# A change to a kernel

A Trainium2 kernel in raw Bass. Each change is traced through the code before it is run; then its result is given, and at the end why.

## The inputs

From the reference program:

~~~python
kernel_name = 'mk_adj_resnorm_d4_adj_r2_d854c2'
~~~

The reference program's inputs, by name, type and shape:

~~~text
x: float32 [64, 128, 256]
adj: int32 [128, 128]
L0_gnn_W: float32 [256, 256]
L0_gnn_a_src: float32 [256]
L0_gnn_a_dst: float32 [256]
L1_gnn_Wq: float32 [256, 256]
L1_gnn_bq: float32 [256]
L1_gnn_Wk: float32 [256, 256]
L1_gnn_bk: float32 [256]
L1_gnn_Wv: float32 [256, 256]
L1_gnn_bv: float32 [256]
L1_gnn_Wo: float32 [256, 256]
L1_gnn_bo: float32 [256]
L2_gnn_W_heads: float32 [4, 256, 256]
L2_gnn_a_heads: float32 [4, 512]
L2_gnn_W_out: float32 [1024, 256]
L2_gnn_a_out: float32 [512]
L2_gnn_w1: float32 [256, 256]
L2_gnn_b1: float32 [256]
L2_gnn_w2: float32 [256, 256]
L2_gnn_b2: float32 [256]
L2_gnn_ln_gamma: float32 [256]
L2_gnn_ln_beta: float32 [256]
L3_gnn_W: float32 [256, 512]
L3_gnn_b: float32 [256]
~~~

## The kernel

This version passes the check below. Parts that the changes do not touch are left out, as marked.

~~~python
from contextlib import ExitStack
import numpy as np
import concourse.bass as bass
from concourse import mybir
F32 = mybir.dt.float32
F32R = mybir.dt.float32r
I32 = mybir.dt.int32
BF16 = mybir.dt.bfloat16
ALU = mybir.AluOpType
ACT = mybir.ActivationFunctionType
AX = mybir.AxisListType.X
P = 128
D = 256
C = D // P
G = 2
H1 = 8
DH = D // H1
R = P // DH
H2 = 4
MASK = -1.0e9
EPS = 1e-5
SLOPE0, SLOPE2 = 0.2, 0.01
STACK = 16 * 3 * R
SCALE = 1.0 / float(np.sqrt(DH))
_COLS = [("W0", C * (D + 2)), ("Wq", C * D), ("Wk", C * D), ("Wv", C * D), ("Wo", C * D),
         ("Wh", H2 * C * D), ("Wout", H2 * C * (D + 2)), ("w1", C * D), ("w2", C * D),
         ("W3", C * 2 * D), ("Wa", C * P), ("adjT", P)]
OFF = {}
WTOT = 0
for _n, _w in _COLS:
# ... lines 31 to 40 stand in the diff
    B = x_n.shape[0]
    NG = B // G
    xn_v = x_n.rearrange("(g b) n d -> g n b d", b=G)
    out_v = out.rearrange("(g b) n d -> g n b d", b=G)
    with ExitStack() as ctx:
        def sb(name, shape, dt=F32):
            return ctx.enter_context(nc.sbuf_tensor(name, shape, dt))
        def sem(name):
            return ctx.enter_context(nc.semaphore(name))
        ps = ctx.enter_context(nc.psum_tensor("ps", [P, 8, 512], F32))
        w_hi = sb("w_hi", [P, WTOT], F32R)
        w_lo = sb("w_lo", [P, WTOT], F32R)
        rowsb = sb("rowsb", [P, len(_ROWS), D])
        colsb = sb("colsb", [P, 4, C])
        ident = sb("ident", [P, P])
# ... lines 56 to 83 left out
        BQ, BK, BV, B1 = range(4)
        xn = sb("xn", [P, G, D])
# ... lines 86 to 92 left out
        xr = sb("xr", [P, G, D])
        xT = sb("xT_hi", [P, C, G * P], F32R), sb("xT_lo", [P, C, G * P], F32R)
        wh = sb("wh_hi", [P, G, D], F32R), sb("wh_lo", [P, G, D], F32R)
        val = sb("val_hi", [P, G, D], F32R), sb("val_lo", [P, G, D], F32R)
        x1T_ = tuple(t[:].rearrange("p g d -> p (g d)").rearrange("p (c n) -> p c n", c=C) for t in wh)
        qq = xT
        kk = sb("k_hi", [P, C, G * P], F32R), sb("k_lo", [P, C, G * P], F32R)
        x2n = sb("x2n", [P, G, D])
        qs = sb("q_stack", [3 * DH, R, C, G * P], F32R)
        ks = sb("k_stack", [3 * DH, R, C, G * P], F32R)
        oT = sb("oT_hi", [P, C, G * P], F32R), sb("oT_lo", [P, C, G * P], F32R)
# ... lines 104 to 108 left out
        f_bn, f_mv, f_rs = sb("f_bn", [P, 2, G, 6]), sb("f_mv", [P, 2, G, 2]), sb("f_rs", [P, 2, G])
        f_ve, f_sh = sb("f_ve", [P, 2, G]), sb("f_sh", [P, 2, G])
        xb = sb("xb", [P, G, D])
        x2 = sb("x2_hi", [P, G, D], F32R), sb("x2_lo", [P, G, D], F32R)
# ... lines 113 to 115 left out
        p2 = sb("p2_hi", [P, G, H2 * P], F32R), sb("p2_lo", [P, G, H2 * P], F32R)
        hT = sb("hT_hi", [P, H2, C, G * P], F32R), sb("hT_lo", [P, H2, C, G * P], F32R)
        wh3 = sb("wh3_hi", [P, G, D], F32R), sb("wh3_lo", [P, G, D], F32R)
        cT = sb("cT_hi", [P, C, G * P], F32R), sb("cT_lo", [P, C, G * P], F32R)
        ec3 = sb("ec3", [P, G, 2])
        ob = sb("ob", [P, G, D])
# ... lines 122 to 127 left out
        b_bn, b_mv, b_rs = sb("b_bn", [P, 3, G, 6]), sb("b_mv", [P, 3, G, 2]), sb("b_rs", [P, 3, G])
        b_ve, b_sh = sb("b_ve", [P, 3, G]), sb("b_sh", [P, 3, G])
        names = """prep_dma prep prep_w prep_id x_in xt_in xt_hi xt_lo wh_ps wh_hi wh_lo ec0
            z0_ps g0_m g0_d g0_t g0_w g0_p g0_r p0_ps p0_hi p0_lo av0_ps
            y0 n0_st n0_mv n0_rs x1 x1T_ps x1T_hi x1T_lo xr q_ps q_hi q_lo k_ps k_hi k_lo v_ps v_hi v_lo
            q_stack k_stack s_ps smax sneg s_p s_rec0 s_rec s_pn p1_ps p1_hi p1_lo o_ps o_hi o_lo wo_ps
            y1 n1_st n1_mv n1_rs x2
            x2T_ps x2T_hi x2T_lo x2_hi x2_lo xb er_ps eT ec_ps ec2 z2_ps g2_m g2_d g2_t g2_w g2_p g2_r g2_pn
            p2_ps p2_hi p2_lo g_ps g_hi g_lo h_ps h_e h_e1 h_f h_hi h_lo wh3_ps wh3_hi wh3_lo ec3
            z3_ps g3_m g3_d g3_t g3_w g3_p g3_r p3_ps p3_hi p3_lo av3_ps o3_e o3_e1 o3
            oT_ps oT_hi oT_lo ob f1_ps hid_hi hid_f hid_lo f2_ps y2 n2_st n2_mv n2_rs n2 n2g y3
            n3_st n3_mv n3_rs x3 x3T_ps x3T_hi x3T_lo x3d mm_ps x3m mj_hi mj_lo am_ps
            y4 n4_st n4_mv n4_rs x4 out""".split()
        S = {n: sem("s_" + n) for n in names}
# ... lines 142 to 145 left out
        def part(pair, *idx):
            return pair[0][idx], pair[1][idx]
# ... lines 148 to 152 left out
        def first(i):
            return type(i) is int and i == 0
# ... lines 155 to 170 left out
        def _(sp):
# ... lines 172 to 176 left out
            def load_xt(i):
                if not first(i):
                    sp.wait_ge(S["p0_ps"], i)
                sp.dma_start(xt[:].rearrange("p c n -> p (c n)"), x_t[i]).then_inc(S["xt_in"], 16)
            def load_x(i):
                if not first(i):
                    sp.wait_ge(S["xr"], i)
                    sp.wait_ge(S["x1T_ps"], i)
                sp.dma_start(xn[:], xn_v[i]).then_inc(S["x_in"], 16)
            def stack(i):
                if not first(i):
                    sp.wait_ge(S["s_ps"], 4 * i)
                for name, pair, dst, order in (("q", qq, qs, (0, 0, 1)), ("k", kk, ks, (0, 1, 0))):
                    sp.wait_ge(S[name + "_hi"], C * (i + 1))
                    sp.wait_ge(S[name + "_lo"], C * (i + 1))
                    for j, which in enumerate(order):
                        for r in range(R):
                            sp.dma_start(f(dst[DH * j:DH * (j + 1), r]), f(pair[which][DH * r:DH * (r + 1)])) \
                              .then_inc(S[name + "_stack"], 16)
            def store(i):
                sp.wait_ge(S["x4"], G * (i + 1))
                sp.dma_start(out_v[i], ob[:]).then_inc(S["out"], 16)
# ... lines 199 to 213 left out
        def _(pool):
# ... lines 215 to 230 left out
            def x0(i):
                pool.wait_ge(S["xt_hi"], i + 1)
                nc.gpsimd.tensor_tensor(xT[1][:], xt[:], f(xT[0][:]), ALU.subtract).then_inc(S["xt_lo"], 1)
            def n0(i):
                rsqrt(i, "n0", f_mv[:, 0], f_ve[:, 0], f_rs[:, 0], f_sh[:, 0])
            def x1_plus(i):
                pool.wait_ge(S["x1"], G * (i + 1))
                if not first(i):
                    pool.wait_ge(S["y1"], i)
                nc.gpsimd.tensor_tensor(xr[:], xn[:], row["bo"], ALU.add).then_inc(S["xr"], 1)
            def norm_probs(u):
                def fn(i):
                    pool.wait_ge(S["s_p"], R * (4 * i + u + 1))
                    pool.wait_ge(S["s_rec"], 4 * i + u + 1)
                    nc.gpsimd.tensor_tensor(sm[:, u % 2], sm[:, u % 2], s1rec[:, u % 2].unsqueeze(2).to_broadcast([P, R, P]),
                                            ALU.mult).then_inc(S["s_pn"], 1)
                return fn
            def n1(i):
                rsqrt(i, "n1", f_mv[:, 1], f_ve[:, 1], f_rs[:, 1], f_sh[:, 1])
            def x2_plus(i):
                nc.gpsimd.tensor_tensor(xb[:], x2n[:], row["beta"], ALU.add).then_inc(S["xb"], 1)
            def x2T(i):
                pool.wait_ge(S["x2_hi"], i + 1)
                nc.gpsimd.tensor_tensor(x2[1][:], x2n[:], f(x2[0][:]), ALU.subtract).then_inc(S["x2_lo"], 1)
            def g2c(i):
                for b in range(G):
                    pool.wait_ge(S["g2_p"], H2 * (G * i + b + 1))
                    pool.wait_ge(S["g2_r"], G * i + b + 1)
                    nc.gpsimd.tensor_tensor(t2[:, b], t2[:, b], b_small[:, 7, b].unsqueeze(2).to_broadcast([P, H2, P]),
                                            ALU.mult).then_inc(S["g2_pn"], 1)
            def h_low(h):
                def fn(i):
                    pool.wait_ge(S["h_hi"], H2 * i + h + 1)
                    nc.gpsimd.tensor_tensor(hT[1][:, h], he[:, h % 2].rearrange("p (c n) -> p c n", c=C), f(hT[0][:, h]),
                                            ALU.subtract).then_inc(S["h_lo"], 1)
                return fn
            def oT_(i):
                pool.wait_ge(S["oT_ps"], i + 1)
# ... lines 269 to 274 stand in the diff
                nc.gpsimd.tensor_tensor(ob[:], ob[:], xb[:], ALU.add).then_inc(S["y3"], 1)
            def n3(i):
                rsqrt(i, "n3", b_mv[:, 1], b_ve[:, 1], b_rs[:, 1], b_sh[:, 1])
            def x3T(i):
                pool.wait_ge(S["x3"], G * (i + 1))
                nc.gpsimd.tensor_tensor(x3d[:], ob[:], row["b3"], ALU.add).then_inc(S["x3d"], 1)
# ... lines 281 to 297 stand in the diff
                for k in range(T):
                    nc.scalar.activation(t[:, k], m[:, k], ACT.Identity, bias=small(5)[:, k:k + 1], scale=slope) \
                      .then_inc(S[n + "_t"], 1)
            def exps(i, n, small, m, t, T, b=0, G_=1):
                for k in range(T):
                    act.wait_ge(S[n + "_w"], T * (G_ * i + b) + k + 1)
                    nc.scalar.activation(t[:, k], m[:, k], ACT.Exp, accum_out=small(6)[:, k:k + 1]) \
                      .then_inc(S[n + "_p"], 1)
            s0 = lambda j: f_small[:, j]
            s3 = lambda j: c_small[:, j]
            def wh_(i):
                whh(i, "wh", wh, 0)
            def g0b(i):
                scaled(i, "g0", s0, m0, t0, SLOPE0, G)
            def g0c(i):
                exps(i, "g0", s0, m0, t0, G)
            def pt0(i):
                if not first(i):
                    act.wait_ge(S["k_stack"], STACK * i)
                high("p0_hi", i + 1, p0[0], ps[:, 1, 0:G * P].rearrange("p (g n) -> p g n", g=G), "p0_ps")
            def x1T(i):
                high("x1T_hi", i + 1, x1T_[0], ps[:, 1, :].rearrange("p (c n) -> p c n", c=C), "x1T_ps")
            def qk(i):
                for n, pair, bank, bias in (("q", qq, 0, BQ), ("k", kk, 1, BK)):
                    for t in range(C):
                        high(n + "_hi", C * (i + 1), pair[0][:, t], ps[:, bank, t * G * P:(t + 1) * G * P], n + "_ps",
# ... lines 324 to 326 left out
            def probs(u):
                def fn(i):
                    act.wait_ge(S["sneg"], 4 * i + u + 1)
                    for r in range(R):
                        nc.scalar.activation(sm[:, u % 2, r], ps[:, 2 + u % 2, r * P:(r + 1) * P], ACT.Exp, bias=s1neg[:, u % 2, r:r + 1],
                                             scale=SCALE, accum_out=s1sum[:, u % 2, r:r + 1]).then_inc(S["s_p"], 1)
                return fn
            def probsT(u):
                def fn(i):
                    high("p1_hi", 4 * i + u + 1, pT[0][:, u % 2], ps[:, 2 + u % 2, :], "p1_ps")
                return fn
            def heads_out(t):
                def fn(i):
                    act.wait_ge(S["o_ps"], 4 * i + G * (t + 1))
                    for r in range(R):
                        q = slice(DH * r, DH * (r + 1))
                        nc.scalar.activation(oT[0][q, t].rearrange("p (g n) -> p g n", g=G), ps[q, 2:2 + G, r * P:(r + 1) * P],
                                             ACT.Identity, bias=colsb[q, BV, t:t + 1]).then_inc(S["o_hi"], 1)
                return fn
            def normed(n, name, dst, rs, shift):
                def fn(i):
                    act.wait_ge(S[n + "_rs"], 4 * (i + 1))
                    for b in range(G):
                        nc.scalar.activation(dst[:, b], dst[:, b], ACT.Identity, bias=shift[:, b:b + 1], scale=rs[:, b:b + 1]) \
                          .then_inc(S[name], 1)
                return fn
            def x2T(i):
                act.wait_ge(S["x2"], G * (i + 1))
                nc.scalar.activation(x2[0][:], x2n[:], ACT.Identity).then_inc(S["x2_hi"], 1)
                high("x2T_hi", i + 1, bT[0][:].rearrange("p c n -> p (c n)"), ps[:, 4, :], "x2T_ps")
            def g2b(i):
                for b in range(G):
                    scaled(i, "g2", lambda j: b_small[:, j, b], m2[:, b], t2[:, b], SLOPE2, H2, b, G)
            def g2c(i):
                for b in range(G):
                    exps(i, "g2", lambda j: b_small[:, j, b], m2[:, b], t2[:, b], H2, b, G)
# ... lines 363 to 384 stand in the diff
                exps(i, "g3", s3, m3, t3, G)
            def pt3(i):
                high("p3_hi", i + 1, p3[0], ps[:, 7, 0:G * P].rearrange("p (g n) -> p g n", g=G), "p3_ps")
            def av3(i):
                act.wait_ge(S["out"], 16 * (i + 1))
                act.wait_ge(S["g3_r"], i + 1)
                for b in range(G):
                    high("o3_e", G * (i + 1), ob[:, b], ps[:, 6, b * D:(b + 1) * D], "av3_ps", ACT.Exp,
                         scale=c_small[:, 7, b:b + 1])
            def oT_(i):
                high("oT_hi", i + 1, cT[0][:].rearrange("p c n -> p (c n)"), ps[:, 7, :], "oT_ps")
            def f1(i):
                for t in range(C):
                    high("hid_hi", C * (i + 1), hid[0][:, t], ps[:, 6, t * G * P:(t + 1) * G * P], "f1_ps", ACT.Relu,
                         bias=colsb[:, B1, t:t + 1])
            def x3T(i):
                high("x3T_hi", i + 1, cT[0][:].rearrange("p c n -> p (c n)"), ps[:, 6, :], "x3T_ps")
            def mm(i):
                for b in range(G):
# ... lines 404 to 417 stand in the diff
            V = nc.vector
            dve.wait_ge(S["prep_dma"], 16 * 8)
            chain = [0]
            def link(ins):
                chain[0] += 1
                ins.then_inc(S["prep_w"], 1)
                dve.wait_ge(S["prep_w"], chain[0])
            rows0 = m2[:].rearrange("p g h n -> p (g h n)"), t2[:].rearrange("p g h n -> p (g h n)"), he[:].rearrange("p g n -> p (g n)")
            def att(k):
                per = G * H2 * P // D
                return rows0[k // per][:, (k % per) * D:(k % per + 1) * D]
            scr = sm[:, 0].rearrange("p r n -> p (r n)")[:, 0:D]
            raw0, rawo = view(w_raw, "W0", C, D + 2), view(w_raw, "Wout", H2 * C, D + 2)
            rawh, rawa = view(w_raw, "Wh", H2, C, D), view(w_raw, "Wa", C, P)
            def product(weight, k, dst):
# ... lines 433 to 443 left out
            link(V.tensor_copy(adj_f[:], adj_i[:]))
            link(V.tensor_scalar(mask[:], adj_f[:], 0.0, MASK, ALU.is_equal, ALU.mult))
            link(V.tensor_scalar(mask2[:], adj_f[:], 0.0, MASK, ALU.is_le, ALU.mult))
            link(V.reduce_sum(deg[:], adj_f[:], axis=AX))
            link(V.tensor_reduce(valid[:, 0:1], mask[:], AX, ALU.max))
            link(V.tensor_scalar(valid[:, 1:2], valid[:, 0:1], 0.0, None, ALU.is_equal))
            link(V.reciprocal(valid[:, 0:1], valid[:, 1:2]))
            link(V.tensor_tensor(valid[:, 2:3], valid[:, 0:1], valid[:, 1:2], ALU.mult))
            link(V.tensor_scalar(rowsb[:, 4], rowsb[:, 4], deg[:], None, ALU.mult))
            link(V.tensor_copy(w_hi[:], w_raw[:]))
            link(V.tensor_tensor(w_lo[:], w_raw[:], f(w_hi[:]), ALU.subtract))
            dve.wait_ge(S["prep_id"], 5)
            link(V.tensor_copy(ident_b[:], ident[:]))
            V.tensor_copy(mask_r[:], mask[:].unsqueeze(1).to_broadcast([P, R, P])).then_inc(S["prep"], 1)
# ... lines 458 to 468 stand in the diff
                dve.wait_ge(S[n + "_m"], k + 1)
                V.tensor_reduce(small(1), m, AX, ALU.max).then_inc(S[n + "_d"], 1)
                dve.wait_ge(S[n + "_d"], 5 * k + 1)
                V.tensor_tensor(small(2), es, small(1), ALU.add).then_inc(S[n + "_d"], 1)
                dve.wait_ge(S[n + "_d"], 5 * k + 2)
                V.scalar_tensor_tensor(small(3), small(2), slope, small(2), ALU.mult, ALU.max).then_inc(S[n + "_d"], 1)
                dve.wait_ge(S[n + "_d"], 5 * k + 3)
                V.tensor_tensor(small(4), es, small(3), ALU.subtract).then_inc(S[n + "_d"], 1)
                V.scalar_tensor_tensor(small(5), es, slope, small(3), ALU.mult, ALU.subtract).then_inc(S[n + "_d"], 1)
            def larger(k, n, small, m, t, T):
                dve.wait_ge(S[n + "_d"], 5 * k + 5)
                for j in range(T):
                    dve.wait_ge(S[n + "_t"], T * k + j + 1)
                    V.scalar_tensor_tensor(m[:, j], m[:, j], small(4)[:, j:j + 1], t[:, j], ALU.add, ALU.max) \
# ... lines 483 to 492 left out
            def x0(i):
                dve.wait_ge(S["xt_in"], 16 * (i + 1))
                if not first(i):
                    dve.wait_ge(S["q_stack"], STACK * i)
                V.tensor_copy(xT[0][:], xt[:]).then_inc(S["xt_hi"], 1)
            def wh_(i):
                edge_columns(i, "wh", ec0, wh, 0, "ec0")
            def g0a(i):
# ... lines 501 to 504 left out
            def g0b(i):
                larger(i, "g0", s0, m0, t0, G)
            def g0c(i):
# ... lines 508 to 511 left out
            def pt0(i):
                low("p0_lo", i + 1, p0[1], ps[:, 1, 0:G * P].rearrange("p (g n) -> p g n", g=G), p0[0], "p0_hi")
            def av0(i):
# ... lines 515 to 517 left out
                for b in range(G):
                    V.scalar_tensor_tensor(xn[:, b], ps[:, 0, b * D:(b + 1) * D], s0(7)[:, b:b + 1], xn[:, b], ALU.mult, ALU.add) \
                     .then_inc(S["y0"], 1)
            def n0(i):
                dve.wait_ge(S["y0"], G * (i + 1))
                stats(i, "n0", xn, f_bn[:, 0], f_mv[:, 0])
            def x1T(i):
                low("x1T_lo", i + 1, x1T_[1], ps[:, 1, :].rearrange("p (c n) -> p c n", c=C), x1T_[0], "x1T_hi")
            def qk(i):
                for n, pair, bank, bias in (("q", qq, 0, BQ), ("k", kk, 1, BK)):
                    dve.wait_ge(S[n + "_hi"], C * (i + 1))
                    for t in range(C):
                        V.scalar_tensor_tensor(pair[1][:, t], ps[:, bank, t * G * P:(t + 1) * G * P],
                                               colsb[:, bias, t:t + 1], f(pair[0][:, t]), ALU.add, ALU.subtract) \
                         .then_inc(S[n + "_lo"], 1)
            def v(i):
                low("v_lo", i + 1, val[1][:].rearrange("p g d -> p (g d)"), ps[:, 0, :],
                    val[0][:].rearrange("p g d -> p (g d)"), "v_hi")
            def scores(u):
                def fn(i):
                    w = u % 2
                    dve.wait_ge(S["s_ps"], 4 * i + u + 1)
                    V.tensor_reduce(s1max[:, w], ps[:, 2 + w, :].rearrange("p (r n) -> p r n", r=R), AX, ALU.max) \
                     .then_inc(S["smax"], 1)
                    dve.wait_ge(S["smax"], 4 * i + u + 1)
                    V.tensor_scalar(s1neg[:, w], s1max[:, w], -SCALE, None, ALU.mult).then_inc(S["sneg"], 1)
                return fn
            def sums(u):
                def fn(i):
                    w = u % 2
                    dve.wait_ge(S["s_p"], R * (4 * i + u + 1))
# ... lines 549 to 554 stand in the diff
                def fn(i):
                    for r in range(R):
                        q = slice(DH * r, DH * (r + 1))
                        dve.wait_ge(S["o_hi"], C * R * i + R * t + r + 1)
                        V.scalar_tensor_tensor(oT[1][q, t].rearrange("p (g n) -> p g n", g=G), ps[q, 2:2 + G, r * P:(r + 1) * P],
                                               colsb[q, BV, t:t + 1], f(oT[0][q, t].rearrange("p (g n) -> p g n", g=G)),
                                               ALU.add, ALU.subtract).then_inc(S["o_lo"], 1)
                return fn
            def wo(i):
                dve.wait_ge(S["wo_ps"], i + 1)
                dve.wait_ge(S["xr"], i + 1)
                if not first(i):
                    dve.wait_ge(S["xb"], i)
                V.tensor_tensor(x2n[:].rearrange("p g d -> p (g d)"), ps[:, 2, :], xr[:].rearrange("p g d -> p (g d)"), ALU.add) \
                 .then_inc(S["y1"], 1)
            def n1(i):
                dve.wait_ge(S["y1"], i + 1)
                stats(i, "n1", x2n, f_bn[:, 1], f_mv[:, 1])
            def x2T(i):
                low("x2T_lo", i + 1, bT[1][:].rearrange("p c n -> p (c n)"), ps[:, 4, :],
                    bT[0][:].rearrange("p c n -> p (c n)"), "x2T_hi")
# ... lines 576 to 581 stand in the diff
                dve.wait_ge(S["ec2"], i + 1)
                for b in range(G):
                    dve.wait_ge(S["z2_ps"], G * i + b + 1)
                    front_of_softmax(G * i + b, "g2", lambda j: b_small[:, j, b],
                                     ps[:, 4 + b, :].rearrange("p (h n) -> p h n", h=H2), mask2, m2[:, b],
                                     ec2[:, b, 0:H2], SLOPE2, H2)
            def g2b(i):
                for b in range(G):
                    larger(G * i + b, "g2", lambda j: b_small[:, j, b], m2[:, b], t2[:, b], H2)
            def g2c(i):
                for b in range(G):
                    dve.wait_ge(S["g2_p"], H2 * (G * i + b + 1))
                    V.reciprocal(b_small[:, 7, b], b_small[:, 6, b]).then_inc(S["g2_r"], 1)
# ... lines 595 to 605 stand in the diff
                    dve.wait_ge(S["h_e"], k)
                    V.tensor_scalar(he[:, h % 2], he[:, h % 2], 1.0, -1.0, ALU.min, ALU.add).then_inc(S["h_e1"], 1)
                    dve.wait_ge(S["h_e1"], k)
# ... lines 609 to 616 stand in the diff
                front_of_softmax(i, "g3", s3, ps[:, 6, 0:G * P].rearrange("p (g n) -> p g n", g=G), mask2, m3,
                                 ec3[:, :, 0], SLOPE2, G)
            def g3b(i):
                larger(i, "g3", s3, m3, t3, G)
            def g3c(i):
                dve.wait_ge(S["g3_p"], G * (i + 1))
                V.reciprocal(s3(7), s3(6)).then_inc(S["g3_r"], 1)
            def pt3(i):
                low("p3_lo", i + 1, p3[1], ps[:, 7, 0:G * P].rearrange("p (g n) -> p g n", g=G), p3[0], "p3_hi")
            def av3(i):
                dve.wait_ge(S["g3_r"], i + 1)
                dve.wait_ge(S["o3_e"], G * (i + 1))
                V.tensor_scalar(ob[:], ob[:], 1.0, -1.0, ALU.min, ALU.add).then_inc(S["o3_e1"], 1)
                dve.wait_ge(S["o3_e1"], i + 1)
                for b in range(G):
                    V.scalar_tensor_tensor(ob[:, b], ps[:, 6, b * D:(b + 1) * D], s3(7)[:, b:b + 1], ob[:, b], ALU.mult, ALU.max) \
                     .then_inc(S["o3"], 1)
            def oT_(i):
                low("oT_lo", i + 1, cT[1][:].rearrange("p c n -> p (c n)"), ps[:, 7, :],
                    cT[0][:].rearrange("p c n -> p (c n)"), "oT_hi")
            def f1(i):
                dve.wait_ge(S["hid_hi"], C * (i + 1))
                for t in range(C):
                    V.tensor_scalar(hidf[:, t], ps[:, 6, t * G * P:(t + 1) * G * P], colsb[:, B1, t:t + 1], 0.0,
# ... lines 641 to 644 left out
            def f2(i):
                dve.wait_ge(S["f2_ps"], i + 1)
                dve.wait_ge(S["ob"], i + 1)
                V.tensor_tensor(ob[:].rearrange("p g d -> p (g d)"), ps[:, 7, :], ob[:].rearrange("p g d -> p (g d)"), ALU.add) \
                 .then_inc(S["y2"], 1)
            def n2(i):
                dve.wait_ge(S["y2"], i + 1)
                stats(i, "n2", ob, b_bn[:, 0], b_mv[:, 0])
            def n3(i):
                dve.wait_ge(S["y3"], i + 1)
                stats(i, "n3", ob, b_bn[:, 1], b_mv[:, 1])
            def x3T(i):
                low("x3T_lo", i + 1, cT[1][:].rearrange("p c n -> p (c n)"), ps[:, 6, :],
                    cT[0][:].rearrange("p c n -> p (c n)"), "x3T_hi")
            def mm(i):
                dve.wait_ge(S["x3d"], i + 1)
                for b in range(G):
                    dve.wait_ge(S["mj_hi"], G * i + b + 1)
                    V.scalar_tensor_tensor(x3d[:, b], ps[:, 6 + b, 0:D], deg[:], x3d[:, b], ALU.mult, ALU.add) \
                     .then_inc(S["x3m"], 1)
                    low("mj_lo", G * i + b + 1, mj[1][:, b], ps[:, 6 + b, D:2 * D], mj[0][:, b], "mj_hi")
            def am(i):
                dve.wait_ge(S["x3m"], G * (i + 1))
                dve.wait_ge(S["am_ps"], i + 1)
                V.tensor_tensor(ob[:].rearrange("p g d -> p (g d)"), ps[:, 6, :], x3d[:].rearrange("p g d -> p (g d)"), ALU.add) \
                 .then_inc(S["y4"], 1)
            def n4(i):
                dve.wait_ge(S["y4"], i + 1)
                stats(i, "n4", ob, b_bn[:, 2], b_mv[:, 2])
# ... lines 674 to 683 stand in the diff
        def _(pe):
            T_ = nc.tensor
            pe.wait_ge(S["prep"], 1)
            def transposes(src, bank):
                for b in range(G):
                    for c in range(C):
                        last = T_.transpose(ps[:, bank, (c * G + b) * P:(c * G + b + 1) * P], src[:, b, c * P:(c + 1) * P], ident[:])
                return last
            def natural(bank, off, width, xt_, b, w, stop_chunks=C):
                for c in range(C):
                    last = three(pe, ps[:, bank, off:off + width], part(xt_, ALL, c, node(b)), part(w, ALL, c, slice(0, width)),
                                 c == 0, c == C - 1)
                return last
            def transposed(bank, t, w, xt_):
                for c in range(C):
# ... lines 699 to 707 left out
            def g0a(i):
# ... lines 709 to 712 left out
            def pt0(i):
# ... lines 714 to 717 left out
            def av0(i):
                pe.wait_ge(S["p0_lo"], i + 1)
                pe.wait_ge(S["wh_lo"], G * (i + 1))
                for b in range(G):
                    three(pe, ps[:, 0, b * D:(b + 1) * D], part(p0, ALL, b), part(wh, ALL, b), True, True).then_inc(S["av0_ps"], 1)
            def x1T(i):
                pe.wait_ge(S["x1"], G * (i + 1))
                transposes(xn, 1).then_inc(S["x1T_ps"], 1)
            def qk(i):
# ... lines 727 to 734 left out
            def scores(u):
                t, b = divmod(u, G)
                def fn(i):
                    if u == 0:
                        pe.wait_ge(S["q_stack"], STACK * (i + 1))
                        pe.wait_ge(S["k_stack"], STACK * (i + 1))
                    elif u >= 2:
                        pe.wait_ge(S["o_lo"], C * R * i + R)
                    T_.matmul(ps[:, 2 + u % 2, :], ident_b[:], mask_r[:].rearrange("p r n -> p (r n)"), start=True, stop=False)
                    for r in range(R):
                        last = T_.matmul(ps[:, 2 + u % 2, r * P:(r + 1) * P], qs[:, r, t, node(b)], ks[:, r, t, node(b)],
                                         start=False, stop=r == R - 1)
                    last.then_inc(S["s_ps"], 1)
                return fn
            def probsT(u):
                t, b = divmod(u, G)
                def fn(i):
                    pe.wait_ge(S["s_pn"], 4 * i + u + 1)
                    for r in range(R):
                        last = T_.transpose(ps[:, 2 + b, r * P:(r + 1) * P], sm[:, u % 2, r], ident[:])
                    last.then_inc(S["p1_ps"], 1)
                return fn
            def heads(t):
                def fn(i):
                    pe.wait_ge(S["v_lo"], i + 1)
                    for b in range(G):
                        u = G * t + b
                        pe.wait_ge(S["p1_lo"], 4 * i + u + 1)
                        three(pe, ps[:, 2 + b, :], part(val, ALL, b, slice(t * P, (t + 1) * P)), part(pT, ALL, u % 2), True, True) \
                            .then_inc(S["o_ps"], 1)
                return fn
            def wo(i):
                pe.wait_ge(S["o_lo"], C * R * (i + 1))
                for b in range(G):
                    last = natural(2, b * D, D, oT, b, Wo)
                last.then_inc(S["wo_ps"], 1)
            def x2T(i):
                pe.wait_ge(S["x2"], G * (i + 1))
                transposes(x2n, 4).then_inc(S["x2T_ps"], 1)
            def er(i):
                pe.wait_ge(S["x2T_lo"], i + 1)
# ... lines 776 to 781 stand in the diff
                for b in range(G):
                    last = T_.transpose(ps[:, 4, b * 2 * H2:(b + 1) * 2 * H2], eT[:, node(b)], ident[0:2 * H2, 0:2 * H2])
                last.then_inc(S["ec_ps"], 1)
            def g2a(i):
                pe.wait_ge(S["ec2"], i + 1)
                for b in range(G):
                    for h in range(H2):
                        last = spread(4 + b, h * P, ec2[:, b, H2 + h:H2 + h + 1])
                    last.then_inc(S["z2_ps"], 1)
            def g2d(i):
                for b in range(G):
                    pe.wait_ge(S["g2_pn"], G * i + b + 1)
# ... lines 794 to 808 stand in the diff
                        pe.wait_ge(S["g_lo"], G * C * (i + 1))
                    if h >= 2:
                        pe.wait_ge(S["h_f"], H2 * i + h - 1)
                    for t in range(C):
                        for c in range(C):
                            last = three(pe, ps[:, 4 + h % 2, t * G * P:(t + 1) * G * P], part(WH, ALL, h, c, slice(t * P, (t + 1) * P)),
# ... lines 815 to 829 stand in the diff
                    pe.wait_ge(S["y4"], i)
                for b in range(G):
                    last = spread(6, b * P, ec3[:, b, 1:2])
                last.then_inc(S["z3_ps"], 1)
            def pt3(i):
                pe.wait_ge(S["g3_p"], G * (i + 1))
                for b in range(G):
                    last = T_.transpose(ps[:, 7, b * P:(b + 1) * P], t3[:, b], ident[:])
                last.then_inc(S["p3_ps"], 1)
            def av3(i):
                pe.wait_ge(S["p3_lo"], i + 1)
                pe.wait_ge(S["wh3_lo"], G * (i + 1))
                for b in range(G):
                    three(pe, ps[:, 6, b * D:(b + 1) * D], part(p3, ALL, b), part(wh3, ALL, b), True, True).then_inc(S["av3_ps"], 1)
            def oT_(i):
                pe.wait_ge(S["o3"], G * (i + 1))
                transposes(ob, 7).then_inc(S["oT_ps"], 1)
            def f1(i):
# ... lines 848 to 850 left out
            def f2(i):
# ... lines 852 to 854 left out
                last.then_inc(S["f2_ps"], 1)
            def x3T(i):
                pe.wait_ge(S["x3"], G * (i + 1))
                transposes(ob, 6).then_inc(S["x3T_ps"], 1)
            def mm(i):
                pe.wait_ge(S["x3T_lo"], i + 1)
                for b in range(G):
                    natural(6 + b, 0, 2 * D, cT, b, W3).then_inc(S["mm_ps"], 1)
            def am(i):
                pe.wait_ge(S["mj_lo"], G * (i + 1))
                for b in range(G):
                    T_.matmul(ps[:, 6, b * D:(b + 1) * D], ADJT, mj[1][:, b], start=True, stop=False)
                    last = T_.matmul(ps[:, 6, b * D:(b + 1) * D], ADJT, mj[0][:, b], start=False, stop=True)
                last.then_inc(S["am_ps"], 1)
            rounds(pe, {
# ... lines 870 to 877 stand in the diff
    from concourse.bass_utils import run_bass_kernel_spmd
    a = {k: np.asarray(v) for k, v in inputs.items()}
    x = a["x"]
    B = x.shape[0]
    NG = B // G
    def chunks(w):
        return w.reshape(-1, P, w.shape[1]).transpose(1, 0, 2)
    def padded(w):
        v = np.zeros((P, w.shape[0] // P, D + 2), np.float32)
        v[:, :, 0:D] = chunks(w)
        return v
    heads = a["L2_gnn_W_heads"]
    w3 = np.concatenate([a["L3_gnn_W"][:, :D].T, a["L3_gnn_W"][:, D:].T], axis=1)
    parts = {"W0": padded(a["L0_gnn_W"]), "Wq": chunks(a["L1_gnn_Wq"].T), "Wk": chunks(a["L1_gnn_Wk"].T),
             "Wv": chunks(a["L1_gnn_Wv"].T), "Wo": chunks(a["L1_gnn_Wo"].T),
# ... lines 893 to 915 left out
~~~

## The check

Each version is built for the chip and then run in the instruction-level simulator with its race detector on. The run must end, and the outputs must be finite and agree with the reference within bounds. A version can fail by a data race, a semaphore race, a deadlock, NaN or inf, wrong values, a read of memory that it has not written, or a refusal by the build. The simulator fills memory that was never written with NaN and refuses most reads of bytes that still belong to an earlier tile.

## Change 1, to the kernel above

~~~diff
--- before.py
+++ after.py
@@ -31,10 +31,21 @@
     OFF[_n] = (WTOT, WTOT + _w)
     WTOT += _w
 ORDER = [tuple(x.split(":")) for x in """
-    B2:g3a F1:x0 B1:x2T F1:wh B1:er B2:g3b F1:g0a B1:g2a B2:g3c F1:g0b B2:pt3 B1:g2b F2:sA F2:sB
-    F1:g0c B2:av3 B1:g2c B2:oT F1:pt0 B1:g2d F2:pA F2:pB B2:f1 F1:av0 B1:gx F2:oA B2:f2 F1:n0 B1:hT0
-    F2:sC F2:sD B2:n2 B1:hT1 F1:x1T F2:pC F2:pD B1:hT2 F1:qk B2:n3 F2:oB B1:hT3 B1:xb
-    B2:x3T F2:wo B1:wh3 B2:mm F2:n1 F1:v B2:am F1:xr B2:n4""".split()]
+    B1:x2T F1:x0  F2:sA F2:sB  B2:g3a
+    B1:er  F1:wh  F2:eA F2:eB  B2:g3b
+    B1:ec  F1:g0a              B2:g3c
+    B1:g2a F1:g0b F2:pA F2:pB  B2:pt3
+    B1:g2b F1:g0c F2:oA        B2:av3
+    B1:g2c F1:pt0 F2:sC F2:sD  B2:oT
+    B1:g2d F1:av0 F1:n0 F2:eC F2:eD B2:f1
+    B1:gx0 F1:n0b              B2:f2 B2:n2
+    B1:gx1 F1:x1T F2:pC F2:pD  B2:n2b
+    B1:hT0 B1:hT1 F1:qk F2:oB  B2:n2c B2:n3
+    B1:hh0 B1:hT2 F1:v         B2:n3b B1:xb
+    B1:hh1 B1:hT3 F2:wo F2:n1  B2:x3T
+    B1:hh2 B2:mm F2:n1b F1:xr
+    B1:hh3 B1:wh3_0            B2:am B2:n4
+    B1:wh3_1                   B2:n4b""".split()]
 PARTS = ("F1", "F2", "B1", "B2")
 _ROWS = ["bo", "b2", "gamma", "beta", "b3"]
 def build(nc, x_n, x_t, weights, adj, adj_t, att_rows, rows, cols, out):
@@ -269,6 +280,7 @@
                 nc.gpsimd.tensor_tensor(ob[:], ob[:], row["b2"], ALU.add).then_inc(S["ob"], 1)
             def n2(i):
                 rsqrt(i, "n2", b_mv[:, 0], b_ve[:, 0], b_rs[:, 0], b_sh[:, 0])
+            def n2c(i):
                 pool.wait_ge(S["n2"], G * (i + 1))
                 nc.gpsimd.tensor_tensor(ob[:], ob[:], row["gamma"], ALU.mult).then_inc(S["n2g"], 1)
                 pool.wait_ge(S["n2g"], i + 1)
@@ -281,17 +293,17 @@
             def n4(i):
                 rsqrt(i, "n4", b_mv[:, 2], b_ve[:, 2], b_rs[:, 2], b_sh[:, 2])
             rounds(pool, {
-                "x0": x0, "n0": n0, "xr": x1_plus, "xb": x2_plus, "pA": norm_probs(0), "pB": norm_probs(1), "pC": norm_probs(2),
-                "pD": norm_probs(3), "n1": n1, "x2T": x2T, "g2c": g2c, "hT0": h_low(0), "hT1": h_low(1),
-                "hT2": h_low(2), "hT3": h_low(3), "oT": oT_, "n2": n2, "n3": n3, "x3T": x3T, "n4": n4})
+                "x0": x0, "n0": n0, "xr": x1_plus, "xb": x2_plus, "eA": norm_probs(0), "eB": norm_probs(1), "eC": norm_probs(2),
+                "eD": norm_probs(3), "n1": n1, "x2T": x2T, "g2c": g2c, "hh0": h_low(0), "hh1": h_low(1),
+                "hh2": h_low(2), "hh3": h_low(3), "oT": oT_, "n2": n2, "n2c": n2c, "n3": n3, "x3T": x3T, "n4": n4})
         @block.scalar
         def _(act):
             act.wait_ge(S["prep"], 1)
             def high(name, count, dst, src, ready, func=ACT.Identity, **kw):
                 act.wait_ge(S[ready], count)
                 nc.scalar.activation(dst, src, func, **kw).then_inc(S[name], 1)
-            def whh(i, n, pair, bank0):
-                for b in range(G):
+            def whh(i, n, pair, bank0, graphs=range(G)):
+                for b in graphs:
                     high(n + "_hi", G * i + b + 1, pair[0][:, b], ps[:, bank0 + b, 0:D], n + "_ps")
             def scaled(i, n, small, m, t, slope, T, b=0, G_=1):
                 act.wait_ge(S[n + "_d"], 5 * (G_ * i + b + 1))
@@ -363,22 +375,28 @@
             def g2d(i):
                 for b in range(G):
                     high("p2_hi", G * i + b + 1, p2[0][:, b], ps[:, 4 + b, :], "p2_ps")
-            def gx(i):
-                for b in range(G):
+            def gx(b):
+                def fn(i):
                     for c in range(C):
                         high("g_hi", C * (G * i + b) + c + 1, hT[0][:, :, c, node(b)],
                              ps[:, 4 + c, :].rearrange("p (h n) -> p h n", h=H2), "g_ps")
+                return fn
             def hT_(h):
                 def fn(i):
                     if h >= 2:
                         act.wait_ge(S["h_lo"], H2 * i + h - 1)
                     high("h_e", H2 * i + h + 1, he[:, h % 2], ps[:, 4 + h % 2, :], "h_ps", ACT.Exp)
+                return fn
+            def h_high(h):
+                def fn(i):
                     act.wait_ge(S["h_f"], H2 * i + h + 1)
                     nc.scalar.activation(hT[0][:, h].rearrange("p c n -> p (c n)"), he[:, h % 2], ACT.Identity) \
                       .then_inc(S["h_hi"], 1)
                 return fn
-            def wh3_(i):
-                whh(i, "wh3", wh3, 4)
+            def wh3_(b):
+                def fn(i):
+                    whh(i, "wh3", wh3, 4, [b])
+                return fn
             def g3b(i):
                 scaled(i, "g3", s3, m3, t3, SLOPE2, G)
             def g3c(i):
@@ -404,14 +422,15 @@
                     high("mj_hi", G * i + b + 1, mj[0][:, b], ps[:, 6 + b, D:2 * D], "mm_ps")
             rounds(act, {
                 "wh": wh_, "g0b": g0b, "g0c": g0c, "pt0": pt0, "x1T": x1T, "qk": qk, "v": v,
-                "sA": probs(0), "sB": probs(1), "sC": probs(2), "sD": probs(3),
+                "eA": probs(0), "eB": probs(1), "eC": probs(2), "eD": probs(3),
                 "pA": probsT(0), "pB": probsT(1), "pC": probsT(2), "pD": probsT(3),
                 "oA": heads_out(0), "oB": heads_out(1),
-                "n0": normed("n0", "x1", xn, f_rs[:, 0], f_sh[:, 0]), "n1": normed("n1", "x2", x2n, f_rs[:, 1], f_sh[:, 1]),
-                "n2": normed("n2", "n2", ob, b_rs[:, 0], b_sh[:, 0]), "n3": normed("n3", "x3", ob, b_rs[:, 1], b_sh[:, 1]),
-                "n4": normed("n4", "x4", ob, b_rs[:, 2], b_sh[:, 2]),
-                "x2T": x2T, "g2b": g2b, "g2c": g2c, "g2d": g2d, "gx": gx, "hT0": hT_(0), "hT1": hT_(1),
-                "hT2": hT_(2), "hT3": hT_(3), "wh3": wh3_, "g3b": g3b, "g3c": g3c, "pt3": pt3, "av3": av3,
+                "n0b": normed("n0", "x1", xn, f_rs[:, 0], f_sh[:, 0]), "n1b": normed("n1", "x2", x2n, f_rs[:, 1], f_sh[:, 1]),
+                "n2b": normed("n2", "n2", ob, b_rs[:, 0], b_sh[:, 0]), "n3b": normed("n3", "x3", ob, b_rs[:, 1], b_sh[:, 1]),
+                "n4b": normed("n4", "x4", ob, b_rs[:, 2], b_sh[:, 2]),
+                "x2T": x2T, "g2b": g2b, "g2c": g2c, "g2d": g2d, "gx0": gx(0), "gx1": gx(1), "hT0": hT_(0), "hT1": hT_(1),
+                "hT2": hT_(2), "hT3": hT_(3), "hh0": h_high(0), "hh1": h_high(1), "hh2": h_high(2), "hh3": h_high(3),
+                "wh3_0": wh3_(0), "wh3_1": wh3_(1), "g3b": g3b, "g3c": g3c, "pt3": pt3, "av3": av3,
                 "oT": oT_, "f1": f1, "x3T": x3T, "mm": mm})
         @block.vector
         def _(dve):
@@ -458,11 +477,11 @@
             def low(name, count, dst, src, high_, ready, hi_count=None):
                 dve.wait_ge(S[ready], count if hi_count is None else hi_count)
                 V.tensor_tensor(dst, src, f(high_), ALU.subtract).then_inc(S[name], 1)
-            def edge_columns(i, n, ec, pair, bank0, e_name):
-                for b in range(G):
+            def edge_columns(i, n, ec, pair, bank0, e_name, graphs=range(G)):
+                for b in graphs:
                     dve.wait_ge(S[n + "_hi"], G * i + b + 1)
                     V.tensor_copy(ec[:, b], ps[:, bank0 + b, D:D + 2]).then_inc(S[e_name], 1)
-                for b in range(G):
+                for b in graphs:
                     low(n + "_lo", G * i + b + 1, pair[1][:, b], ps[:, bank0 + b, 0:D], pair[0][:, b], n + "_hi")
             def front_of_softmax(k, n, small, z, msk, m, es, slope, T):
                 V.tensor_tensor(m, z, msk[:].unsqueeze(1).to_broadcast([P, T, P]), ALU.add).then_inc(S[n + "_m"], 1)
@@ -549,6 +568,10 @@
                     V.reciprocal(s1rec[:, w], s1sum[:, w]).then_inc(S["s_rec0"], 1)
                     dve.wait_ge(S["s_rec0"], 4 * i + u + 1)
                     V.tensor_scalar(s1rec[:, w], s1rec[:, w], valid[:, 2:3], None, ALU.mult).then_inc(S["s_rec"], 1)
+                return fn
+            def probsT(u):
+                def fn(i):
+                    w = u % 2
                     low("p1_lo", 4 * i + u + 1, pT[1][:, w], ps[:, 2 + w, :], pT[0][:, w], "p1_hi")
                 return fn
             def heads_out(t):
@@ -576,6 +599,7 @@
             def er(i):
                 dve.wait_ge(S["er_ps"], i + 1)
                 V.tensor_copy(eT[:], ps[0:2 * H2, 5, 0:G * P]).then_inc(S["eT"], 1)
+            def ec(i):
                 dve.wait_ge(S["ec_ps"], i + 1)
                 V.tensor_copy(ec2[:], ps[:, 4, 0:G * 2 * H2].rearrange("p (g e) -> p g e", g=G)).then_inc(S["ec2"], 1)
             def g2a(i):
@@ -595,11 +619,12 @@
             def g2d(i):
                 for b in range(G):
                     low("p2_lo", G * i + b + 1, p2[1][:, b], ps[:, 4 + b, :], p2[0][:, b], "p2_hi")
-            def gx(i):
-                for b in range(G):
+            def gx(b):
+                def fn(i):
                     for c in range(C):
                         low("g_lo", C * (G * i + b) + c + 1, hT[1][:, :, c, node(b)],
                             ps[:, 4 + c, :].rearrange("p (h n) -> p h n", h=H2), hT[0][:, :, c, node(b)], "g_hi")
+                return fn
             def hT_(h):
                 def fn(i):
                     k = H2 * i + h + 1
@@ -609,8 +634,10 @@
                     V.tensor_tensor(he[:, h % 2], ps[:, 4 + h % 2, :], he[:, h % 2], ALU.max) \
                      .then_inc(S["h_f"], 1)
                 return fn
-            def wh3_(i):
-                edge_columns(i, "wh3", ec3, wh3, 4, "ec3")
+            def wh3_(b):
+                def fn(i):
+                    edge_columns(i, "wh3", ec3, wh3, 4, "ec3", [b])
+                return fn
             def g3a(i):
                 dve.wait_ge(S["z3_ps"], i + 1)
                 dve.wait_ge(S["ec3"], G * (i + 1))
@@ -674,10 +701,11 @@
             rounds(dve, {
                 "x0": x0, "wh": wh_, "g0a": g0a, "g0b": g0b, "g0c": g0c, "pt0": pt0, "av0": av0, "n0": n0, "x1T": x1T,
                 "qk": qk, "v": v, "sA": scores(0), "sB": scores(1), "sC": scores(2), "sD": scores(3),
-                "pA": sums(0), "pB": sums(1), "pC": sums(2), "pD": sums(3), "oA": heads_out(0), "oB": heads_out(1),
+                "eA": sums(0), "eB": sums(1), "eC": sums(2), "eD": sums(3),
+                "pA": probsT(0), "pB": probsT(1), "pC": probsT(2), "pD": probsT(3), "oA": heads_out(0), "oB": heads_out(1),
                 "wo": wo, "n1": n1,
-                "x2T": x2T, "er": er, "g2a": g2a, "g2b": g2b, "g2c": g2c, "g2d": g2d, "gx": gx,
-                "hT0": hT_(0), "hT1": hT_(1), "hT2": hT_(2), "hT3": hT_(3), "wh3": wh3_,
+                "x2T": x2T, "er": er, "ec": ec, "g2a": g2a, "g2b": g2b, "g2c": g2c, "g2d": g2d, "gx0": gx(0), "gx1": gx(1),
+                "hT0": hT_(0), "hT1": hT_(1), "hT2": hT_(2), "hT3": hT_(3), "wh3_0": wh3_(0), "wh3_1": wh3_(1),
                 "g3a": g3a, "g3b": g3b, "g3c": g3c, "pt3": pt3, "av3": av3, "oT": oT_, "f1": f1, "f2": f2,
                 "n2": n2, "n3": n3, "x3T": x3T, "mm": mm, "am": am, "n4": n4})
         @block.tensor
@@ -776,6 +804,7 @@
                 for c in range(C):
                     last = three(pe, ps[:, 5, 0:G * P], part(WA, ALL, c), part(bT, ALL, c), c == 0, c == C - 1)
                 last.then_inc(S["er_ps"], 1)
+            def ec(i):
                 count = value(pe, i + 1)
                 pe.wait_ge(S["prep"], 1)
                 pe.wait_ge(S["eT"], count)
@@ -794,15 +823,16 @@
                     for h in range(H2):
                         last = T_.transpose(ps[:, 4 + b, h * P:(h + 1) * P], t2[:, b, h], ident[:])
                     last.then_inc(S["p2_ps"], 1)
-            def gx(i):
-                pe.wait_ge(S["x2_lo"], i + 1)
-                pe.wait_ge(S["p2_lo"], G * (i + 1))
-                for b in range(G):
+            def gx(b):
+                def fn(i):
+                    pe.wait_ge(S["x2_lo"], i + 1)
+                    pe.wait_ge(S["p2_lo"], G * (i + 1))
                     for c in range(C):
                         if b:
                             pe.wait_ge(S["g_lo"], C * (G * i + b - 1) + c + 1)
                         three(pe, ps[:, 4 + c, :], part(x2, ALL, b, slice(c * P, (c + 1) * P)), part(p2, ALL, b), True, True) \
                             .then_inc(S["g_ps"], 1)
+                return fn
             def hT_(h):
                 def fn(i):
                     if h == 0:
@@ -815,15 +845,14 @@
                                          part(hT, ALL, h, c), c == 0, c == C - 1)
                     last.then_inc(S["h_ps"], 1)
                 return fn
-            def wh3_(i):
-                pe.wait_ge(S["h_f"], H2 * (i + 1))
-                for b in range(G):
+            def wh3_(b):
+                def fn(i):
+                    pe.wait_ge(S["h_lo"], H2 * (i + 1))
                     for k in range(H2 * C):
-                        if b == 0 and k % C == 0:
-                            pe.wait_ge(S["h_lo"], H2 * i + k // C + 1)
                         last = three(pe, ps[:, 4 + b, 0:D + 2], part(hT, ALL, k // C, k % C, node(b)), part(WOUT, ALL, k), k == 0,
                                      k == H2 * C - 1)
                     last.then_inc(S["wh3_ps"], 1)
+                return fn
             def g3a(i):
                 pe.wait_ge(S["ec3"], G * (i + 1))
                 if not first(i):
@@ -870,8 +899,8 @@
                 "wh": wh_, "g0a": g0a, "pt0": pt0, "av0": av0, "x1T": x1T, "qk": qk, "v": v,
                 "sA": scores(0), "sB": scores(1), "sC": scores(2), "sD": scores(3),
                 "pA": probsT(0), "pB": probsT(1), "pC": probsT(2), "pD": probsT(3), "oA": heads(0), "oB": heads(1), "wo": wo,
-                "x2T": x2T, "er": er, "g2a": g2a, "g2d": g2d, "gx": gx, "hT0": hT_(0), "hT1": hT_(1), "hT2": hT_(2),
-                "hT3": hT_(3), "wh3": wh3_, "g3a": g3a, "pt3": pt3, "av3": av3, "oT": oT_, "f1": f1, "f2": f2,
+                "x2T": x2T, "er": er, "ec": ec, "g2a": g2a, "g2d": g2d, "gx0": gx(0), "gx1": gx(1), "hT0": hT_(0), "hT1": hT_(1), "hT2": hT_(2),
+                "hT3": hT_(3), "wh3_0": wh3_(0), "wh3_1": wh3_(1), "g3a": g3a, "pt3": pt3, "av3": av3, "oT": oT_, "f1": f1, "f2": f2,
                 "x3T": x3T, "mm": mm, "am": am})
 def kernel(**inputs):
     import concourse.bacc as bacc
~~~

### Trace

1. The diff, hunk by hunk.
 - `ORDER` is rewritten: new phases `eA..eD`, `ec`, `gx0/gx1`, `hh0..hh3`, `wh3_0/wh3_1`, `n0b/n1b/n2b/n3b/n4b`, `n2c`.
 - Pool: `n2` is split into `n2` and `n2c` (`ob`, `n2`, `n2g`); norm_probs moves to `e*`, h_low to `hh*`.
 - Scalar: `whh` takes `graphs`; `gx` goes per graph (banks 4, 5); `hT_` is split into exp and `h_high`; `wh3_` goes per graph (banks 4, 5); tables change.
 - Vector: `edge_columns` takes `graphs`; `sums` is split, with `probsT` doing `p1_lo`; `er` is split into `er` and `ec`; `gx` and `wh3_` go per graph.
 - Tensor: `er` is split; `gx` and `wh3_` go per graph; `wh3_` drops its `h_f` wait and waits for all four `h_lo`.

2. Pool's split of `n2`. Does `n2c` wait for the scalar engine's normalisation? It opens with `pool.wait_ge(S["n2"], G * (i + 1))`, incremented by `n2b`. `n2b` is one line earlier in `ORDER` than `n2c`, and needs `n2_rs` from Pool's `n2`, earlier again. No cycle.

3. Softmax of F2. Scalar `eA` waits `sneg` for u=0, which Vector `sA` gives; Vector `eA` waits `s_p` 4; Pool `eA` waits `s_p` and `s_rec`; PE `pA` waits `s_pn`. Can `eC` overwrite `sm[:, 0]` while PE transposes it? Scalar `pA` waits `p1_ps` before `eC` is issued on that same FIFO engine. Bank 2 for `sC`: PE waits `o_lo >= C*R*i + R`, after `p1_lo` and the scalar reads. `pT[:, 0]` rewritten at `pC` follows scalar `oA`, which waited `o_ps`. Closed.

4. `er`/`ec`. PE `er` writes bank 5 after `x2T_lo`; Vector `er` copies to `eT`; PE `ec` waits `eT` and transposes into bank 4, whose x2T readers finished before `x2T_lo`. Closed by that wait.

5. `gx`. PE `gx0` waits `p2_lo` for both graphs before writing banks 4 and 5. PE `gx1` waits for `g_lo` at `C*G*i + 1`, then `C*G*i + 2`, before reusing bank 4 and then bank 5. The `hT0` wait `S["g_lo"], G * C * (i + 1)` is unchanged. Closed.

6. `hT`/`hh`. For i=0: scalar `hT2` waits `h_lo >= 1`, supplied by Pool `hh0`, which needs scalar `hh0`, issued before `hT2`; that needs `h_f >= 1` from Vector `hT0`. `hT3` needs `h_lo >= 2`, with `hh1` just ahead of it. No deadlock. PE `hT2` waits `h_f >= 1` before rewriting bank 4, `hT3` waits 2 for bank 5. In-place `hT[:, h]` is overwritten after `h_f`, hence after `h_ps`. Closed.

7. PE `wh3_0` and the dropped `h_f` wait. Can it overwrite bank 4 or 5 while Vector reads hT2 or hT3? It waits `h_lo >= H2*(i+1)`; each `h_lo` follows an `h_hi`, which follows `wait_ge(S["h_f"], H2*i + h + 1)`. So all `h_f` are implied. Closed by that chain.

8. Readers of `wh3_0` in bank 4: scalar `high("wh3_hi", ...)` from `ps[:, 4, 0:D]`, Vector `V.tensor_copy(ec[:, b], ps[:, bank0 + b, D:D + 2])`, then Vector `low("wh3_lo", ...)` from bank 4. Which PE write to bank 4 comes next, and what does it wait for? In `ORDER`, PE issues `wh3_0`, `am` (bank 6), `wh3_1` (bank 5), and then in the next round the first token, `B1:x2T`: `pe.wait_ge(S["x2"], G * (i + 1))` and `transposes(x2n, 4)`.
 `am` waits `mj_lo`. Vector produces that in `mm`, before its own `wh3_0`, so it says nothing of the later reads. `wh3_1` waits only `h_lo`, already complete at `wh3_0`.

9. Does `x2` cover the gap? In the old order `F2:n1` followed `B1:wh3`: Vector's n1 statistics and the scalar normalisation giving `x2` stood behind the wh3 reads on both FIFO engines, so `x2` implied those reads had finished. `B2:g3a`, with its `ec3` wait, also stood before `B1:x2T`.
 In the new order `F2:n1` is on the `hh1` line and `F2:n1b` on the `hh2` line, both before `wh3_0`. The `x2` increments therefore come earlier on the scalar queue than `wh3_hi`, and depend on nothing in Vector's `wh3_0`. `B2:g3a` now comes after `B1:x2T`, so its `ec3` wait comes too late.

10. With numbers: while B1 handles graph pair 0, F2 handles pair 1 in that round and raises `x2` to 4 in `n1b`. PE then does `wh3_0` for pair 0 into bank 4, `wh3_1` into bank 5, and `x2T` for pair 1 with a wait of `x2 >= 4`, already met. Nothing on PE between them waits `wh3_hi`, `wh3_lo` or `ec3` of pair 0. PE may transpose into bank 4 while the scalar or Vector engine still reads it. The Trainium skill's PSUM page says the hardware neither arbitrates nor stalls there: two engines in one bank and quadrant raise a collision. The last B1 round has no successor; each earlier one has this gap.

11. Could the round driver order it? The body of `rounds` (within the lines left out at 155-170) is not printed, so whether it holds a barrier cannot be read; the printed per-iteration waits guard cross-round reuse by count, which suggests free-running engines. Bank 5 is safe: PE `er` waits `x2T_lo`, and Vector's low for x2T is queued behind its `wh3_1` reads.

12. Other cross-round reuse. Bank 2 for next-round `sA`: PE has passed `x2T`, and `x2` follows `y1`, the read of bank 2 by Vector `wo`. Banks 6 and 7: `g3a` keeps its `y4` wait and `am` waits `mj_lo`. `ec3`: Vector `g3a` waits `z3_ps` before later `wh3_0` writes. `xb`: Pool's `n2c` read precedes `B1:xb` on Pool, with the `n3_mv` wait of Pool's `n3` between them, which follows that read's `y3`, and Vector `wo` waits `xb`. The wait of Vector `wo` on Pool's `xb` stands after it in `ORDER`, so no cycle.

13. Weighing: no cycle, new unwritten operand or arithmetic change was found. One gap remains: PE `x2T` writing bank 4 against the scalar and Vector reads of `wh3_0` from the previous round, with no semaphore between. The race detector needs only the missing order, not an unlucky schedule. The forecast is a data race on bank 4, the unseen driver being the only doubt.

Verdict before the run: it fails with a data race (chance of passing: 8 in 100).

### Result

The version failed with a data race.

~~~text
PsumBankConflict: PSUM bank conflict (core 0): PE WRITE(ps) and the earlier Activation READ(ps) both use PSUM bank 4, partitions 0-31, and nothing orders them: the earlier instruction is Activation instruction #138 and engine PE is only synchronized with Activation instructions through #137.
Prior Instruction I-961 : ACT Activation wait:S[s_wh3_ps]>=1 out=[dt.float32r@wh3_hi_set:[[512, 128], [1, 256]]] in=[dt.float32@ps_set+2048:[[4096, 128], [1, 256]], 0, 1, 0] func=ActivationFunctionType.Identity  update:S[s_wh3_hi]++1
Current Instruction I-3894 :  PE Matmult wait:S[s_x2]>=4 out=[dt.float32@ps_set+2048:[[4096, 128], [1, 128]]] in=[dt.float32@ident_set:[[128, 128], [1, 128]], dt.float32@x2n_set:[[512, 128], [1, 128]]] start_tensor_calc=True stop_tensor_calc=True is_transpose=True tile_size=(128, 128) tile_position=(0, 0) 
~~~

## Trying a fix

Steps 8 to 10 found this fault: the PE write waiting `s_x2>=4` is `x2T`, and Activation read #138, updating `s_wh3_hi`, is the previous round's `wh3_0` in bank 4. PE is synchronized only through #137. PE `x2T` must wait for earlier `wh3_lo`, covering both readers.

~~~diff
--- before.py
+++ after.py
@@ -799,4 +799,6 @@
             def x2T(i):
                 pe.wait_ge(S["x2"], G * (i + 1))
+                if not first(i):
+                    pe.wait_ge(S["wh3_lo"], G * i)
                 transposes(x2n, 4).then_inc(S["x2T_ps"], 1)
             def er(i):
~~~

At `G * i`, every earlier `wh3_lo` has arrived. Each follows its `wh3_hi` wait and, on Vector, the `ec3` copies, so all bank 4 readers are ordered. Both `wh3` phases precede the next `x2T` in `ORDER`, and the next increments need later PE work, so neither a cycle nor a count race appears. Bank 5 keeps its `x2T_lo` chain. A hidden fault in left-out aliases or waits is the main remaining risk. Chance of passing: 87 in 100.

The patched version passed the check.

The run confirms that the wait on `wh3_lo` closes the reported gap and that no second fault shows in the simulator; the patched version was not run on a chip. The patch cures the fault. Bank 4 needs graph 0's count, `G * i - 1`; `G * i` also gives up the overlap of `x2T` with graph 1's `wh3` reads in bank 5. The printed lines show no other place to mend.

## Why change 1 failed

Before the change the `F2:n1` token followed `B1:wh3`, so the scalar instructions that raise `x2` stood behind the wh3 reads on that queue. PE also passed the `ec3` wait of `B2:g3a` before `B1:x2T`. The new `ORDER` puts `F2:n1b` before `B1:wh3_0` and `B2:g3a` after `B1:x2T`, so neither wait orders the write into bank 4 after the scalar read.

A chip would be harmed if the accesses overlapped: the Trainium skill's PSUM page says colliding engines raise an error and readers mostly get wrong data.

The trace in hindsight. The forecast was right. Step 9 decided it, by showing that `x2` no longer stands behind the wh3 reads; step 10 gave the reported pair. Step 11 rested on the left-out body of `rounds`; the message settles that doubt, since nothing there ordered the pair. The Vector reads of bank 4 named in step 10 are likely exposed too, though the message names only the Activation read; the wait in the patched version covers both.

To carry over. When an issue order is rearranged across engines, list for each PSUM bank and 32-partition quadrant the next access by another engine, and check that the waits before it still imply the end of every earlier access there. A semaphore may have covered those accesses only through the old order on their queues.
